# A change to a kernel

A Trainium2 kernel in raw Bass. Each change is traced through the code before it is run; then its result is given, and at the end why.

## The inputs

The reference program's inputs, by name, type and shape:

~~~text
L0_attn_x: float32 [1, 2048, 512]
L0_attn_ln1_g: float32 [512]
L0_attn_ln1_b: float32 [512]
L0_attn_ln2_g: float32 [512]
L0_attn_ln2_b: float32 [512]
L0_attn_tm_decay: float32 [512]
L0_attn_tm_first: float32 [512]
L0_attn_tm_mk: float32 [1, 1, 512]
L0_attn_tm_mv: float32 [1, 1, 512]
L0_attn_tm_mr: float32 [1, 1, 512]
L0_attn_Wk: float32 [512, 512]
L0_attn_Wv: float32 [512, 512]
L0_attn_Wr: float32 [512, 512]
L0_attn_Wo: float32 [512, 512]
L0_attn_cm_mk: float32 [1, 1, 512]
L0_attn_cm_mr: float32 [1, 1, 512]
L0_attn_Wkey: float32 [2048, 512]
L0_attn_Wval: float32 [512, 2048]
L0_attn_Wcr: float32 [512, 512]
L0_ffn_w_gate_up: float32 [4096, 512]
L0_ffn_w_down: float32 [512, 2048]
~~~

## The kernel

This version passes the check below. Parts that the changes do not touch are left out, as marked.

~~~python
from contextlib import ExitStack
import concourse.bass as bass
from concourse import mybir
ALU = mybir.AluOpType
ACT = mybir.ActivationFunctionType
F32 = mybir.dt.float32
F32R = mybir.dt.float32r
P = 128
H = 512
INNER = 2048
TOKENS = 2048
KT = H // P
BT = 512
BLOCKS = TOKENS // BT
SUBS = BT // P
EPS = 1e-5
# ... lines 17 to 32 left out
PAIRS = BLOCKS // 2
KEY_UNITS = INNER // (2 * P)
GATE_UNITS = INNER // P
KEYS = PAIRS * KEY_UNITS
UNITS = KEYS + PAIRS * GATE_UNITS
FIRST = (0, KEY_UNITS, KEYS, KEYS + GATE_UNITS)
# ... lines 39 to 45 stand in the diff
A11, A12, A22, S1, S2, S3, S4 = range(SEVEN)
B11, B21, B22, T4, T1, T2, T3 = range(SEVEN)
MADE_ORDER = (B11, T3, T2, B21, T1, T4, B22)
def stage_of(u):
    return max(n for n in range(STAGE_COUNT) if FIRST[n] <= u)
def stage_start(u):
    return u in FIRST
def is_key(u):
    return u < KEYS
def chunk_of(u):
# ... lines 56 to 67 stand in the diff
    g, b = divmod(h, 2)
# ... lines 69 to 77 stand in the diff
    x_blocks = x.rearrange("o (b s p) h -> (o b) p s h", p=P, s=SUBS)
    out_blocks = out.rearrange("o (b s p) h -> (o b) p s h", p=P, s=SUBS)
    with ExitStack() as ctx:
        def sb(name, shape, dt=F32):
            return ctx.enter_context(nc.sbuf_tensor(name, shape, dt))
        def sem(name):
            return ctx.enter_context(nc.semaphore(name))
        ident = sb("ident", [P, P])
# ... lines 86 to 88 left out
        moments = sb("moments", [P, SUBS, 6])
        stats1 = sb("stats1", [P, BLOCKS, SUBS, 2])
        stats2 = sb("stats2", [P, SUBS, 2])
        var_eps = sb("var_eps", [P, 2, SUBS])
        rstd1 = sb("rstd1", [P, BLOCKS, 2, SUBS])
        rstd2 = sb("rstd2", [P, SUBS])
        minus_half = sb("minus_half", [P, 2, SUBS])
        TILE = 4 * BT
        AT_OPERAND = 0
        AT_WEIGHTS = AT_OPERAND + BLOCKS * KT * 2 * TILE
        AT_FEAT = AT_WEIGHTS + 16 * 2 * TILE
        AT_RESID = AT_FEAT + 4 * KT * BLOCKS * (1 + BT)
# ... lines 101 to 106 left out
        def at(name, offset, shape, dt=F32):
            return nc.alloc_sbuf_tensor_at(name, shape, dt, offset=base + offset)
# ... lines 109 to 111 left out
        resid = at("resid", AT_RESID, [P, BLOCKS, SUBS, H])
        made = at("made", AT_MADE, [P, RING, BT])
        staging = at("staging", AT_STAGING, [P, STAGES, 512])
        e2 = at("e2", AT_E2, [P, BT])
        ROW = 2 * TILE
        LEFT = 2 * SEVEN * HALF * 4
        combo = at("combo", AT_OPERAND, [P, SEVEN, 2, 2, BT], F32R)
        raw = [at("raw0", AT_OPERAND + SEVEN * 4 * TILE, [P, KT, BT]),
               at("raw1", AT_WEIGHTS + 12 * ROW, [P, KT, BT])]
        quart = at("quart", AT_WEIGHTS + 14 * ROW, [P, 2 * QUARTERS, HALF])
        left = [at("left0", AT_WEIGHTS + 8 * ROW, [P, 2, SEVEN, HALF], F32R),
                at("left1", AT_WEIGHTS, [P, 2, SEVEN, HALF], F32R)]
# ... lines 124 to 131 stand in the diff
        bank = [ctx.enter_context(nc.psum_tensor(f"bank{i}", [P, 512], F32)) for i in range(8)]
        A, B = bank[:4], bank[4:]
# ... lines 134 to 139 stand in the diff
            return early(item) if item < EARLY else staging[:, item % STAGES, :]
        def token_tile(b, s):
            return feat[:, s, b, 1:1 + BT]
        def place(kind, b, k, part):
            if kind == "cr" and b == BLOCKS - 1:
                return last_cr[:, k, part, :]
            if kind == "cr":
                return weights[:, (ROW_K, ROW_V)[b % 2] + k, part, :]
            return operand[:, slot_of(kind, b), k, part, :]
        def combined(c, k):
            return {B11: raw[0][:, k, :], T2: raw[0][:, k, :], B21: raw[0][:, k + 2, :], T4: raw[0][:, k + 2, :],
                    T1: raw[1][:, k, :], B22: raw[1][:, k + 2, :], T3: extra[:, k, :]}[c]
        def made_at(n):
            return made[:, n % RING, :]
# ... lines 154 to 159 left out
        x1_kept = [sem(f"x1_kept{b}") for b in range(BLOCKS)]
        gate_kept = [sem(f"gate_kept{b}") for b in range(BLOCKS)]
# ... lines 162 to 165 left out
        ln_moments, ln_stats, ln_var = sem("ln_moments"), sem("ln_stats"), sem("ln_var")
        ln_rstd, half_set = sem("ln_rstd"), sem("half_set")
# ... lines 168 to 174 left out
        g_e2, g_done = sem("g_e2"), sem("g_done")
        xn_ready, o_psum, x1_ready = sem("xn_ready"), sem("o_psum"), sem("x1_ready")
        z2_ready, t2_psum, h2_ready = sem("z2_ready"), sem("t2_psum"), sem("h2_ready")
# ... lines 178 to 183 stand in the diff
        p1, p2, p3, p4, p5, p6, p7 = (sem(f"product{n}") for n in range(1, 8))
        x_copied, seventh_copied = sem("x_copied"), sem("seventh_copied")
        z_seeded, v_summed = sem("z_seeded"), sem("v_summed")
        silu_done, gated = sem("silu_done"), sem("gated")
# ... lines 188 to 194 stand in the diff
        def silu_by(u, n):
            return (4 * u if is_key(u) else 4 * KEYS + 2 * (u - KEYS)) + n + 1
        KEY_TILES = ((0, 0), (0, 1), (1, 1), (1, 0))
        block = ctx.enter_context(nc.Block())
        @block.sync
        def _(sp):
            def load(item, source):
                if item >= EARLY + STAGES:
                    sp.wait_ge(item_done, item - STAGES + 1)
                sp.dma_start(staging[:, item % STAGES, :], source).then_inc(staged[item % STAGES], 16)
            def load_early(items):
                for item in items:
                    sp.dma_start(early(item), wts[item]).then_inc(early_loaded[item], 16)
            def load_x_again(b):
                sp.wait_ge(op_made, operand_at("v", b) + KT)
                sp.dma_start(feat[:, :, b, 1:1 + BT], x_blocks[b]).then_inc(x_again[b], 16)
            def keep_x1(b):
                sp.wait_ge(x_onto[b], 16)
                sp.dma_start(kept_x1[b], resid[:, b]).then_inc(x1_kept[b], 16)
            def keep_gate(b):
                sp.wait_ge(sr_ready, SUBS * (b + 1))
                sp.dma_start(kept_gate[b], feat[:, :, b % 2, 1:1 + BT]).then_inc(gate_kept[b], 16)
            def load_quart(u):
# ... lines 218 to 227 stand in the diff
                        sp.wait_ge(cr_psum, SUBS * BLOCKS)
                    else:
                        sp.wait_ge(right_lo, t - 1)
                    n = t % (2 * KEY_UNITS) if t < 2 * KEYS else 2 * KEY_UNITS + (t - 2 * KEYS) % GATE_UNITS
                    sp.dma_start(tall_staged[t % 2][:], tall[n]).then_inc(tall_loaded[t % 2], 16)
# ... lines 233 to 245 stand in the diff
            sp.dma_start(ident[:], identity).then_inc(ident_loaded, 16)
            load_early(range(ITEM_R, ITEM_K))
            sp.dma_start(resid[:, 1], x_blocks[1]).then_inc(x_loaded[0], 16)
            load_early(range(ITEM_K, ITEM_V))
            for b in range(2, BLOCKS):
                sp.dma_start(resid[:, b], x_blocks[b]).then_inc(x_loaded[b - 1], 16)
# ... lines 252 to 263 left out
            keep_gate(1)
            keep_x1(3)
            keep_gate(2)
# ... lines 267 to 289 stand in the diff
            def three_passes(acc, left, right, first, last):
                pe.matmul(acc, left(0), right(0), start=first, stop=False)
                pe.matmul(acc, left(0), right(1), start=False, stop=False)
                return pe.matmul(acc, left(1), right(0), start=False, stop=last)
            def product(acc, u, a, c, fresh):
                if stage_start(u):
                    pe.wait_ge(combo_lo, 2 * (SEVEN * stage_of(u) + MADE_ORDER.index(c) + 1))
                wts_of = left[u % 2]
                for k in range(2):
                    hi, lo = (wts_of[:, part, a, k * P:(k + 1) * P] for part in range(2))
                    pe.matmul(acc[:], hi, combo[:, c, k, 0, :], start=fresh and k == 0, stop=False, skip_group_check=True)
                    pe.matmul(acc[:], hi, combo[:, c, k, 1, :], start=False, stop=False, skip_group_check=True)
                    mm = pe.matmul(acc[:], lo, combo[:, c, k, 0, :], start=False, stop=k == 1, skip_group_check=True)
                return mm
            def features(kind, b, item, row, banks, done, bank_free, by_operand, between=None):
                def weight(j, k, part):
                    return weights[:, row + k, part, j * P:(j + 1) * P]
                if by_operand:
                    for k in range(KT):
# ... lines 309 to 316 left out
                        for j in range(KT):
                            mm = pe.matmul(banks[j][:], weight(j, k, 0), place(kind, b, k, 1), start=False,
# ... lines 319 to 323 left out
                else:
                    for j in range(KT):
                        bank_free(j)
                        for k in range(KT):
# ... lines 328 to 330 left out
                            mm = three_passes(banks[j][:], lambda p: weight(j, k, p),
                                              lambda p: place(kind, b, k, p), k == 0, k == KT - 1)
                        mm.then_inc(done, 1)
            def tokens(kind, b, item, row, done, bank_free):
                for s in range(SUBS):
                    bank_free(s)
                    for k in range(KT):
# ... lines 338 to 340 left out
                        mm = three_passes(B[s][:], lambda p: place(kind, b, k, p)[:, s * P:(s + 1) * P],
                                          lambda p: weights[:, row + k, p, :], k == 0, k == KT - 1)
                    mm.then_inc(done, 1)
            def transposes(source, banks, done, bank_free):
                for k in range(KT):
                    bank_free(k)
                    for s in range(SUBS):
                        mm = pe.transpose(banks[k][:, s * P:(s + 1) * P], source(s)[:, k * P:(k + 1) * P], ident[:])
                    mm.then_inc(done, 1)
            def first_norm1():
                for s in range(SUBS):
                    pe.wait_ge(z1_ready, s + 1)
                    for k in range(KT):
                        mm = pe.transpose(A[k][:, s * P:(s + 1) * P], resid[:, 0, s, k * P:(k + 1) * P], ident[:])
# ... lines 355 to 384 left out
            def norm2(b):
# ... lines 386 to 391 left out
                transposes(lambda s: token_tile(b, s), A, t2_psum, bank_free)
            def channel_receptance(b):
                def bank_free(s):
                    if b:
                        pe.wait_ge(sr_ready, SUBS * (b - 1) + s + 1)
# ... lines 397 to 405 stand in the diff
                after = [j for j in range(BLOCKS) if NORM3_AFTER[j] <= n < NORM3_AFTER[j] + SUBS]
                if after:
                    pe.wait_ge(t3_kept, SUBS * after[0] + s + 1)
                elif n >= SUBS:
                    pe.wait_ge(added, n - SUBS + 1)
# ... lines 411 to 417 stand in the diff
                for s in range(SUBS):
# ... lines 419 to 439 stand in the diff
                    pe.wait_ge(silu_done, silu_by(u - 1, 2))
                else:
                    pe.wait_ge(gated, 2 * (u - KEYS))
                product(V, u, S3, T3, True).then_inc(p7, 1)
                some(0)
                pe.wait_ge(x_copied, u + 1)
                product(Y, u, S2, T2, False).then_inc(p6, 1)
                product(X, u, A12, B21, False).then_inc(p2, 1)
                some(1)
                pe.wait_ge(z_seeded, u + 1)
                product(Y, u, S1, T1, False).then_inc(p5, 1)
                some(2)
                product(Z, u, A22, T4, False).then_inc(p4, 1)
                pe.wait_ge(v_summed, u + 1)
                product(Y, u, S4, B22, False).then_inc(p3, 1)
# ... lines 455 to 476 left out
            channel_receptance(1)
            norm2(3)
            channel_receptance(2)
# ... lines 480 to 488 stand in the diff
                act.wait_ge(staged[parity], 8 * (item - parity) + (16 - 8 * EARLY))
                act.activation(weights[:, row, 0, :], staging[:, parity, :], ACT.Copy).then_inc(w_hi, 1)
            def early_hi(item, row):
                for k in range(KT):
                    act.wait_ge(early_loaded[item + k], 16)
                    act.activation(weights[:, row + k, 0, :], early(item + k), ACT.Copy).then_inc(w_hi, 1)
# ... lines 495 to 497 left out
            def operand_hi(kind, b, k):
                n = operand_at(kind, b) + k
                act.wait_ge(op_made, n + 1)
                act.activation(place(kind, b, k, 0), made[:, n % RING, :], ACT.Copy).then_inc(op_hi, 1)
# ... lines 502 to 560 left out
            def rest_of_ck(b):
# ... lines 562 to 566 left out
                else:
                    act.wait_ge(combo_lo, 2 * SEVEN)
                for k in range(KT):
                    act.activation(raw[b % 2][:, k, :], feat[:, k, b, 0:BT], ACT.Copy,
                                   scale=rest[:, MIXES["ck"], k:k + 1]).then_inc(ck_rest, 1)
            def channel_receptance(b):
# ... lines 573 to 576 left out
                else:
                    act.wait_ge(gate_kept[b - 2], 16)
                for s in range(SUBS):
                    act.wait_ge(cr_psum, SUBS * b + s + 1)
# ... lines 581 to 594 stand in the diff
                    g, i = t // 2, t % 2
                    act.wait_ge(tall_loaded[i], 16 * (g + 1))
                    if g >= 2:
                        act.wait_ge(out_psum, 2 * SUBS * (g - 1))
                    else:
                        act.wait_ge(cr_psum, SUBS * BLOCKS)
                    act.activation(right[:, g % 2, i, 0, :], tall_staged[i][:], ACT.Copy).then_inc(right_hi, 1)
            def combo_hi_of(stage, c):
                if stage:
                    act.wait_ge(used[c], FIRST[stage])
                else:
                    act.wait_ge(o_psum, SUBS * BLOCKS)
                if c in (T1, T2, T3, T4):
                    act.wait_ge(t_made, 8 * stage + 2 * ((T3, T1, T2, T4).index(c) + 1))
                elif stage < 2:
                    act.wait_ge(ck_made, 2 * KT * (stage + 1))
                else:
                    act.wait_ge(t3_kept, 2 * SUBS * (stage - 1))
# ... lines 613 to 621 stand in the diff
                if u:
                    act.wait_ge(inner_lo, tile - RING + 1)
                else:
                    act.wait_ge(op_lo, OPERANDS)
                act.activation(made_at(tile), source[:], ACT.Silu).then_inc(silu_done, 1)
                if u == 0 and n == 0:
                    act.wait_ge(ck_made, KT * BLOCKS)
                    act.wait_ge(gate_kept[BLOCKS - 2], 16)
                    act.wait_ge(gate_kept[BLOCKS - 1], 16)
                act.wait_ge(silu_done, tile + 1)
                inner_hi_tile(tile, 2 * u + b, i)
            def gate_tile(u, b, source):
                tile = 4 * KEYS + 2 * (u - KEYS) + b
                act.wait_ge(inner_lo, tile - RING + 1)
                act.activation(made_at(tile), source[:], ACT.Silu).then_inc(silu_done, 1)
            def gated_hi(u):
                for b in range(2):
                    n = 2 * (u - KEYS) + b
# ... lines 640 to 648 stand in the diff
                after = stage_of(u + 1) if u + 1 < UNITS and stage_start(u + 1) else None
                act.wait_ge(p1, u + 1)
                if u:
                    act.wait_ge(silu_done, silu_by(u - 1, 3 if is_key(u - 1) else 1))
                else:
                    act.wait_ge(sr_ready, SUBS * BLOCKS)
                act.activation(Y[:], X[:], ACT.Copy).then_inc(x_copied, 1)
                if after is not None:
                    combo_hi_of(after, B11)
# ... lines 658 to 660 left out
                act.activation(seventh[:], V[:], ACT.Copy).then_inc(seventh_copied, 1)
                if u == 0:
                    rest_of_ck(2)
                if u > KEYS:
# ... lines 665 to 684 stand in the diff
                if is_key(u):
                    act.wait_ge(p4, u + 1)
# ... lines 687 to 689 left out
                act.wait_ge(p3, u + 1)
                if is_key(u):
# ... lines 692 to 694 left out
                if after is not None:
# ... lines 696 to 756 left out
        def _(dve):
# ... lines 758 to 784 left out
            def norm_stats(n, tile_of, stats, again=False):
                for s in range(SUBS):
                    dve.bn_stats(moments[:, s, :], tile_of(s)).then_inc(ln_moments, 1)
                for s in range(SUBS):
                    dve.wait_ge(ln_moments, SUBS * n + s + 1)
                    dve.bn_aggr(stats[:, s, :], moments[:, s, :]).then_inc(ln_stats, 1)
                dve.wait_ge(ln_stats, SUBS * (n + 1))
                if again:
                    var_of_both(stats[:, :, 1], slice(None), ln_var)
                else:
                    dve.tensor_scalar(var_eps[:, 0], stats[:, :, 1], EPS, None, ALU.add).then_inc(ln_var, 1)
# ... lines 796 to 861 left out
            def output(b, tiles=range(SUBS)):
                for s in tiles:
                    dve.wait_ge(o_psum, SUBS * b + s + 1)
                    dve.wait_ge(xn_ready, SUBS * b + s + 1)
                    dve.tensor_tensor(resid[:, b, s, :], B[s][:], resid[:, b, s, :], ALU.add).then_inc(x1_ready, 1)
# ... lines 867 to 869 left out
            def norm2(b):
                dve.wait_ge(ln_rstd, BLOCKS + b)
                for s in range(SUBS):
                    dve.tensor_scalar(token_tile(b, s), resid[:, b, s, :], stats2[:, s, 0:1], rstd2[:, s:s + 1],
                                      ALU.subtract, ALU.mult).then_inc(z2_ready, 1)
            def mix_cr(b):
                n = operand_at("cr", b)
                for k in range(KT):
                    dve.wait_ge(cr_rest, KT * b + k + 1)
                    tile = made[:, (n + k) % RING, :]
                    dve.scalar_tensor_tensor(out=tile, in0=feat[:, k, b, 1:1 + BT],
                                             scalar=vec[:, 5 + MIXES["cr"], k:k + 1], in1=tile,
                                             op0=ALU.mult, op1=ALU.add).then_inc(op_made, 1)
            def mix_ck(b):
                for k in range(KT):
                    dve.wait_ge(ck_rest, KT * b + k + 1)
                    tile = raw[b % 2][:, k, :]
                    dve.scalar_tensor_tensor(out=tile, in0=feat[:, k, b, 1:1 + BT],
# ... lines 888 to 899 stand in the diff
                    dve.wait_ge(item_done, ITEMS)
                if stage < 2:
                    dve.wait_ge(ck_made, 2 * KT * (stage + 1))
                else:
                    dve.wait_ge(t3_kept, 2 * SUBS * (stage - 1))
                for k in range(2):
                    dve.tensor_tensor(combined(T3, k), raw[1][:, k + 2, :], raw[1][:, k, :],
                                      ALU.subtract).then_inc(t_made, 1)
                for k in range(2):
                    dve.tensor_tensor(raw[1][:, k, :], raw[1][:, k, :], raw[0][:, k, :],
                                      ALU.subtract).then_inc(t_made, 1)
            def combo_lo_of(stage, c):
                for k in range(2):
                    dve.wait_ge(combo_hi, 2 * (SEVEN * stage + MADE_ORDER.index(c)) + k + 1)
                    dve.tensor_tensor(combo[:, c, k, 1, :], combined(c, k), combo[:, c, k, 0, :].bitcast(F32),
                                      ALU.subtract).then_inc(combo_lo, 1)
            def make_t2(stage):
                dve.wait_ge(combo_lo, 2 * (SEVEN * stage + MADE_ORDER.index(B11) + 1))
                dve.wait_ge(t_made, 8 * stage + 4)
                for k in range(2):
                    dve.tensor_tensor(raw[0][:, k, :], raw[1][:, k + 2, :], raw[1][:, k, :],
                                      ALU.subtract).then_inc(t_made, 1)
            def make_t4(stage):
                dve.wait_ge(combo_lo, 2 * (SEVEN * stage + MADE_ORDER.index(B21) + 1))
                dve.wait_ge(t_made, 8 * stage + 6)
# ... lines 925 to 932 stand in the diff
                    dve.wait_ge(x1_kept[b], 16)
# ... lines 934 to 955 stand in the diff
                if u == 0:
                    dve.wait_ge(sr_ready, SUBS * BLOCKS)
                elif is_key(u - 1):
                    dve.wait_ge(silu_done, silu_by(u - 1, 1))
                dve.tensor_tensor(Z[:], Y[:], seventh[:], ALU.add).then_inc(z_seeded, 1)
            def sum_v(u):
                dve.wait_ge(p5, u + 1)
                dve.tensor_tensor(V[:], Y[:], seventh[:], ALU.add).then_inc(v_summed, 1)
            def gate(u, b):
                n = 2 * (u - KEYS) + b
# ... lines 966 to 969 left out
                    dve.wait_ge(v_summed, u + 1)
                tile = made_at(4 * KEYS + n)
# ... lines 972 to 1021 stand in the diff
            first_norm1()
            constants()
# ... lines 1024 to 1073 left out
            right_sums(0)
            combo_lo_of(0, B11)
            make_t2(0)
            combo_lo_of(0, T3)
            edge(3, h2_ready)
            mix_cr(3)
            combo_lo_of(0, T2)
            combo_lo_of(0, B21)
            make_t4(0)
            combo_lo_of(0, T1)
            combo_lo_of(0, T4)
# ... lines 1085 to 1093 stand in the diff
                pool.tensor_tensor(weights[:, row, 1, :], raw, weights[:, row, 0, :].bitcast(F32),
                                   ALU.subtract).then_inc(item_done, 1)
            def matrix_lo(item, row, rows=range(KT)):
# ... lines 1097 to 1099 left out
            def x_added(b):
                pool.wait_ge(z2_ready, SUBS * (b + 1))
                pool.dma_start(resid[:, b], x_blocks[b], accum_op=ALU.add).then_inc(x_onto[b], 16)
            def operand_lo(kind, b, tiles=range(KT)):
                n = operand_at(kind, b)
                for k in tiles:
                    pool.wait_ge(op_hi, n + k + 1)
                    pool.tensor_tensor(place(kind, b, k, 1), made[:, (n + k) % RING, :],
                                       place(kind, b, k, 0).bitcast(F32), ALU.subtract).then_inc(op_lo, 1)
            def first_norm1():
                for s in range(SUBS):
                    pool.wait_ge(first_var, 2 * (s + 1))
                    pool.tensor_tensor(rstd1[:, 0, :, s], var_eps[:, :, s], minus_half[:, :, s],
                                       ALU.pow).then_inc(first_rstd, 1)
            def norm1(b):
                pool.wait_ge(ln_var, 2 * b)
                pool.tensor_tensor(rstd1[:, b], var_eps[:], minus_half[:], ALU.pow).then_inc(ln_rstd, 1)
            def norm(n):
# ... lines 1118 to 1127 stand in the diff
                    pool.wait_ge(right_hi, t + 1)
                    pool.tensor_tensor(right[:, g % 2, i, 1, :], tall_staged[i][:],
# ... lines 1130 to 1150 stand in the diff
                        inner_lo_tile(4 * u + n, 2 * u + KEY_TILES[n][0], KEY_TILES[n][1])
            pool.memset(minus_half[:], -0.5).then_inc(half_set, 1)
# ... lines 1153 to 1195 left out
def kernel(**inputs):
# ... lines 1197 to 1206 left out
    pieces = []
# ... lines 1208 to 1211 left out
    wide = [quarters(w_key[n * HALF:n * HALF + P], w_key[n * HALF + P:(n + 1) * HALF]) for n in range(KEY_UNITS)]
# ... lines 1213 to 1230 left out
~~~

## The check

Each version is built for the chip and then run in the instruction-level simulator with its race detector on. The run must end, and the outputs must be finite and agree with the reference within bounds. A version can fail by a data race, a semaphore race, a deadlock, NaN or inf, wrong values, a read of memory that it has not written, or a refusal by the build. The simulator fills memory that was never written with NaN and refuses most reads of bytes that still belong to an earlier tile. The race detector takes semaphore waits and drains, with what follows from them, as order. Queue order serves between TensorE's matmuls and transposes, except in the row-tile case below; on another engine it does not order a compute instruction's write after an earlier compute instruction's read, whatever the distance. It also counts as data races, when nothing orders them, two engines on one PSUM bank and 32-partition quadrant, reads included; two matmuls from different row tiles of one tiling mode into one bank and quadrant; and two Pool instructions in which different Q7 cores both read or both write the same 16 partitions, the cores being counted from each operand's start partition. A wait on an engine's compute instruction covers its earlier compute instructions. Most reads of SBUF or PSUM bytes last written under another tensor's name are refused, padding included.

## Change 1, to the kernel above

~~~diff
--- before.py
+++ after.py
@@ -39,7 +39,6 @@
 STAGE_COUNT = len(FIRST)
 CHUNKS = 2 * KEYS
 HALVES = 2 * CHUNKS
-TAIL = (HALVES - 2, HALVES - 1)
 SEVEN = 7
 HALF = 2 * P
 QUARTERS = 4
@@ -56,12 +55,18 @@
     return u if u < KEYS else KEYS + (u - KEYS) // 2
 def pair_of_chunk(g):
     return (g // KEY_UNITS) % 2 if g < KEYS else (g - KEYS) // KEY_UNITS
-def halves_in(u):
-    if u == 0:
-        return ()
+LAG = SUBS // 2
+def tiles_until(u):
     if u < KEYS:
-        return (2 * (u - 1), 2 * (u - 1) + 1)
-    return (u + KEYS - 2,)
+        return 2 * SUBS * u
+    return SUBS * (u + KEYS - 1) - LAG
+def tiles_in(u, slot):
+    first, last = (tiles_until(u - 1), tiles_until(u)) if u else (0, 0)
+    if u == KEYS:
+        return (first + slot // 2,) if slot % 2 == 0 else ()
+    share = (last - first) // 4
+    return tuple(range(first + share * slot, first + share * (slot + 1)))
+TILES = SUBS * HALVES
 def block_of_half(h):
     return 2 * pair_of_chunk(h // 2) + h % 2
 def inner_tiles_by(h):
@@ -69,9 +74,20 @@
     if g < KEYS:
         return 4 * g + 2 * b + 2
     return 4 * KEYS + 4 * (g - KEYS) + 2 + b + 1
-FIN_UNIT = (KEY_UNITS + 1, KEY_UNITS + 4, KEYS + 1, KEYS + 5)
-NORM3_UNIT = tuple(u + 2 for u in FIN_UNIT)
-NORM3_AFTER = tuple(SUBS * (halves_in(u)[-1] + 1) for u in NORM3_UNIT)
+FIN_UNIT = (KEY_UNITS + 1, KEY_UNITS + 3, KEYS + 3, KEYS + 7)
+NORM3_UNIT = tuple(u + 3 for u in FIN_UNIT)
+NORM3_AFTER = tuple(tiles_until(u) for u in NORM3_UNIT)
+SUMS_UNIT = (None, 4, KEYS - 1, FIRST[3] - 4)
+FRESH = tuple(u for u in range(UNITS) if stage_of(u) % 2 == 0)
+def is_fresh(u):
+    return stage_of(u) % 2 == 0
+def fresh_until(u):
+    return len([f for f in FRESH if f < u])
+def weights_of(u):
+    return u % KEY_UNITS if is_key(u) else KEY_UNITS + (u - KEYS) % GATE_UNITS
+def same_parity(us, u):
+    return len([f for f in us if f <= u and f % 2 == u % 2])
+CACHED = tuple(u for u in range(UNITS) if not is_fresh(u))
 VECTORS = ["ln1_g", "ln1_b", "ln2_g", "ln2_b", "tm_first", "tm_mr", "tm_mk", "tm_mv", "cm_mr", "cm_mk"]
 MIXES = {"r": 0, "k": 1, "v": 2, "cr": 3, "ck": 4}
 def build(nc, x, wts, wide, tall, vectors, identity, out):
@@ -124,8 +140,8 @@
         tall_staged = [at("tall_staged0", AT_WEIGHTS + 8 * ROW + LEFT, [P, H]),
                        at("tall_staged1", AT_WEIGHTS + LEFT, [P, H])]
         right = at("right", AT_WEIGHTS + 4 * ROW, [P, 2, 2, 2, H], F32R)
-        inner = at("inner", AT_FEAT, [P, 3, 2, 2, BT], F32R)
-        fin = at("fin", AT_FEAT + 12 * TILE, [P, SUBS, H])
+        inner = at("inner", AT_FEAT, [P, 4, 2, 2, BT], F32R)
+        fin = raw
         last_cr = at("last_cr", AT_RESID, [P, KT, 2, BT], F32R)
         extra = staging
         seventh = e2
@@ -134,6 +150,8 @@
         X, Y, V, Z = B
         kept = nc.dram_tensor("kept", (2, BLOCKS, P, SUBS, H), F32, kind="Internal").ap()
         kept_gate, kept_x1 = kept[0], kept[1]
+        kept_left = nc.dram_tensor("kept_left", (KEY_UNITS + GATE_UNITS, P, 2, SEVEN, HALF), F32,
+                                   kind="Internal").ap()
         def early(item):
             return feat[:, item % KT, 2 + item // KT, 1:1 + BT]
         def landing(item):
@@ -178,6 +196,8 @@
         cr_psum, sr_ready = sem("cr_psum"), sem("sr_ready")
         quart_loaded, sums_done = sem("quart_loaded"), sem("sums_done")
         left_hi, left_lo = sem("left_hi"), sem("left_lo")
+        left_kept = [sem(f"left_kept{n}") for n in range(2)]
+        left_loaded = [[sem(f"left_loaded{n}_{part}") for part in range(2)] for n in range(2)]
         tall_loaded = [sem(f"tall_loaded{n}") for n in range(2)]
         right_hi, right_lo = sem("right_hi"), sem("right_lo")
         t_made, combo_hi, combo_lo = sem("t_made"), sem("combo_hi"), sem("combo_lo")
@@ -188,7 +208,7 @@
         inner_hi, inner_lo = sem("inner_hi"), sem("inner_lo")
         out_psum, added = sem("out_psum"), sem("added")
         fin_loaded = [sem(f"fin_loaded{n}") for n in range(2)]
-        x2_gated, x2_made = sem("x2_gated"), sem("x2_made")
+        x2_gated, x2_made, x2_moments = sem("x2_gated"), sem("x2_made"), sem("x2_moments")
         z3_ready, t3_psum, t3_kept = sem("z3_ready"), sem("t3_psum"), sem("t3_kept")
         out_stored = sem("out_stored")
         used = {B11: p1, T3: p7, T2: p6, B21: p2, T1: p5, T4: p4, B22: p3}
@@ -218,10 +238,12 @@
                 if u == 0:
                     sp.wait_ge(o_psum, SUBS * BLOCKS)
                 else:
-                    sp.wait_ge(left_lo, 2 * u)
-                    sp.wait_ge(left_hi, 2 * u)
-                n = u % KEY_UNITS if is_key(u) else KEY_UNITS + (u - KEYS) % GATE_UNITS
-                sp.dma_start(quart[:, 0:QUARTERS, :], wide[n]).then_inc(quart_loaded, 16)
+                    sp.wait_ge(left_lo, 2 * fresh_until(u))
+                    sp.wait_ge(left_hi, 2 * fresh_until(u))
+                sp.dma_start(quart[:, 0:QUARTERS, :], wide[weights_of(u)]).then_inc(quart_loaded, 16)
+            def keep_left(u):
+                sp.wait_ge(left_lo, 2 * (fresh_until(u) + 1))
+                sp.dma_start(kept_left[weights_of(u)], left[u % 2][:].bitcast(F32)).then_inc(left_kept[u % 2], 16)
             def load_tall(u):
                 for t in (2 * u, 2 * u + 1) if is_key(u) else (KEYS + u,):
                     if t < 2:
@@ -233,13 +255,10 @@
             def load_fin(j, s):
                 if s >= 2:
                     sp.wait_ge(x2_made, SUBS * j + s - 1)
-                elif j:
-                    sp.wait_ge(t3_psum, SUBS * j)
-                else:
-                    sp.wait_ge(x1_kept[0], 16)
-                    sp.wait_ge(gate_kept[BLOCKS - 1], 16)
-                sp.dma_start(fin[:, 2 * (s % 2), :], kept_gate[j][:, s, :]).then_inc(fin_loaded[s % 2], 16)
-                sp.dma_start(fin[:, 2 * (s % 2) + 1, :], kept_x1[j][:, s, :]).then_inc(fin_loaded[s % 2], 16)
+                else:
+                    sp.wait_ge(combo_lo, 2 * SEVEN * (2 + j // 2))
+                sp.dma_start(fin[j % 2][:, 2 * (s % 2), :], kept_gate[j][:, s, :]).then_inc(fin_loaded[s % 2], 16)
+                sp.dma_start(fin[j % 2][:, 2 * (s % 2) + 1, :], kept_x1[j][:, s, :]).then_inc(fin_loaded[s % 2], 16)
             for n in range(SUBS):
                 sp.dma_start(resid[:, 0, n], x_blocks[0][:, n, :]).then_inc(x_first[n], 16)
             sp.dma_start(vec[:], vectors).then_inc(vec_loaded, 16)
@@ -267,23 +286,29 @@
             load_quart(1)
             keep_gate(3)
             load_tall(0)
+            keep_left(0)
             for u in range(1, UNITS):
                 load_tall(u)
-                if u + 1 < UNITS:
+                if u + 1 in FRESH:
                     load_quart(u + 1)
+                if u in FRESH:
+                    keep_left(u)
                 for j in range(BLOCKS):
+                    if u == FIN_UNIT[j] - 1:
+                        load_fin(j, 0)
+                        load_fin(j, 1)
                     if u == FIN_UNIT[j]:
-                        for s in range(SUBS):
-                            load_fin(j, s)
+                        load_fin(j, 2)
+                        load_fin(j, 3)
                 if u == FIRST[3] + 4:
                     for b in range(2):
                         sp.wait_ge(added, SUBS * (2 * (KEYS + KEY_UNITS)))
                         sp.dma_start(out_blocks[b], resid[:, b]).then_inc(out_stored, 16)
-            for h in TAIL:
-                for s in range(SUBS):
-                    sp.wait_ge(added, SUBS * h + s + 1)
-                    sp.dma_start(out_blocks[block_of_half(h)][:, s, :],
-                                 resid[:, block_of_half(h), s]).then_inc(out_stored, 16)
+            for n in range(TILES - 2 * SUBS, TILES):
+                h, s = divmod(n, SUBS)
+                sp.wait_ge(added, n + 1)
+                sp.dma_start(out_blocks[block_of_half(h)][:, s, :],
+                             resid[:, block_of_half(h), s]).then_inc(out_stored, 16)
             sp.wait_ge(out_stored, 16 * (2 + 2 * SUBS))
         @block.tensor
         def _(pe):
@@ -397,9 +422,9 @@
                     else:
                         pe.wait_ge(x1_ready, SUBS * (BLOCKS - 1) + s + 1)
                 tokens("cr", b, ITEM_CR, ROW_CR, cr_psum, bank_free)
-            def out_half(h, s):
+            def out_tile(n):
+                h, s = divmod(n, SUBS)
                 g = h // 2
-                n = SUBS * h + s
                 if s == 0:
                     pe.wait_ge(inner_lo, inner_tiles_by(h))
                     pe.wait_ge(right_lo, 2 * g + 2)
@@ -411,7 +436,7 @@
                 else:
                     pe.wait_ge(h2_ready, KT * BLOCKS)
                 for i in range(2):
-                    mm = three_passes(A[s][:], lambda p: inner[:, h % 3, i, p, s * P:(s + 1) * P],
+                    mm = three_passes(A[s][:], lambda p: inner[:, h % 4, i, p, s * P:(s + 1) * P],
                                       lambda p: right[:, g % 2, i, p, :], i == 0, i == 1)
                 mm.then_inc(out_psum, 1)
             def norm3(j):
@@ -419,21 +444,24 @@
                     pe.wait_ge(z3_ready, SUBS * j + s + 1)
                     pe.wait_ge(added, NORM3_AFTER[j] - SUBS + s + 1)
                     for k in range(KT):
-                        mm = pe.transpose(A[s][:, k * P:(k + 1) * P], fin[:, s, k * P:(k + 1) * P], ident[:])
+                        mm = pe.transpose(A[s][:, k * P:(k + 1) * P], fin[j % 2][:, s, k * P:(k + 1) * P], ident[:])
                     mm.then_inc(t3_psum, 1)
             def unit(u):
-                pieces = [(h, s) for h in halves_in(u) for s in range(SUBS)]
-                share = len(pieces) // 4
-                def some(n):
-                    for h, s in pieces[share * n:share * (n + 1)]:
-                        out_half(h, s)
-                pe.wait_ge(left_lo, 2 * u + 1)
+                def some(slot):
+                    for n in tiles_in(u, slot):
+                        out_tile(n)
+                def left_there(part):
+                    if u in FRESH:
+                        pe.wait_ge(left_lo, 2 * fresh_until(u) + part + 1)
+                    else:
+                        pe.wait_ge(left_loaded[u % 2][part], 16 * same_parity(CACHED, u))
+                left_there(0)
                 if u:
                     pe.wait_ge(silu_done, silu_by(u - 1, 0))
                 else:
                     pe.wait_ge(sr_ready, SUBS * (BLOCKS - 1) + 1)
                 product(X, u, A11, B11, True).then_inc(p1, 1)
-                pe.wait_ge(left_lo, 2 * u + 2)
+                left_there(1)
                 if u == 0:
                     pe.wait_ge(sr_ready, SUBS * (BLOCKS - 1) + 3)
                 elif is_key(u - 1):
@@ -480,9 +508,8 @@
             channel_receptance(3)
             for u in range(UNITS):
                 unit(u)
-            for h in TAIL:
-                for s in range(SUBS):
-                    out_half(h, s)
+            for n in range(tiles_until(UNITS - 1), TILES):
+                out_tile(n)
         @block.scalar
         def _(act):
             def weight_hi(item, row, parity):
@@ -581,14 +608,16 @@
                     act.activation(token_tile(b % 2, s), B[s][:], ACT.Sigmoid).then_inc(sr_ready, 1)
             def unit_left_hi(u, part):
                 if part == 0:
-                    act.wait_ge(quart_loaded, 16 * (u + 1))
+                    act.wait_ge(quart_loaded, 16 * (fresh_until(u) + 1))
                     if u >= 2:
                         act.wait_ge(p3, u - 1)
                     else:
                         act.wait_ge(cr_psum, SUBS * (BLOCKS if u else 2))
+                    if u - 2 in FRESH:
+                        act.wait_ge(left_kept[u % 2], 16 * same_parity(FRESH, u - 2))
                     act.activation(left[u % 2][:, 0, 0:3, :], quart[:, 1:4, :], ACT.Copy).then_inc(left_hi, 1)
                 else:
-                    act.wait_ge(sums_done, 4 * (u + 1))
+                    act.wait_ge(sums_done, 4 * (fresh_until(u) + 1))
                     act.activation(left[u % 2][:, 0, 3:7, :], quart[:, 4:8, :], ACT.Copy).then_inc(left_hi, 1)
             def unit_right_hi(u):
                 for t in (2 * u, 2 * u + 1) if is_key(u) else (KEYS + u,):
@@ -613,9 +642,9 @@
                 for k in range(2):
                     act.activation(combo[:, c, k, 0, :], combined(c, k), ACT.Copy).then_inc(combo_hi, 1)
             def inner_hi_tile(n, h, i):
-                if h >= 3:
-                    act.wait_ge(out_psum, SUBS * (h - 2))
-                act.activation(inner[:, h % 3, i, 0, :], made_at(n), ACT.Copy).then_inc(inner_hi, 1)
+                if h >= 4:
+                    act.wait_ge(out_psum, SUBS * (h - 3))
+                act.activation(inner[:, h % 4, i, 0, :], made_at(n), ACT.Copy).then_inc(inner_hi, 1)
             def key_tile(u, n, source):
                 tile = 4 * u + n
                 b, i = KEY_TILES[n]
@@ -640,9 +669,8 @@
                     act.wait_ge(gated, n + 1)
                     inner_hi_tile(4 * KEYS + n, 2 * chunk_of(u) + b, u % 2)
             def norm3(j):
-                act.wait_ge(combo_lo, 2 * SEVEN * (2 + j // 2))
+                act.wait_ge(t3_psum, SUBS * (j + 1))
                 for s in range(SUBS):
-                    act.wait_ge(t3_psum, SUBS * j + s + 1)
                     act.activation(raw[j % 2][:, :, s * P:(s + 1) * P], A[s][:].rearrange("p (k t) -> p k t", k=KT),
                                    ACT.Copy).then_inc(t3_kept, 1)
             def unit(u):
@@ -665,20 +693,22 @@
                     gated_hi(u - 1)
                 if after is not None:
                     combo_hi_of(after, T3)
-                if u + 1 < UNITS:
+                if u + 1 in FRESH:
                     unit_left_hi(u + 1, 0)
-                unit_right_hi(u)
+                if is_key(u):
+                    unit_right_hi(u)
                 if after is not None:
                     combo_hi_of(after, T2)
                 if u == 0:
                     rest_of_ck(3)
-                if u + 1 < UNITS:
+                if u + 1 in FRESH:
                     unit_left_hi(u + 1, 1)
                 act.wait_ge(p2, u + 1)
                 if is_key(u):
                     key_tile(u, 0, X)
                 else:
                     gate_tile(u, 0, X)
+                    unit_right_hi(u)
                 if after is not None:
                     combo_hi_of(after, B21)
                     combo_hi_of(after, T1)
@@ -888,12 +918,13 @@
                                              scalar=vec[:, 5 + MIXES["ck"], k:k + 1], in1=tile,
                                              op0=ALU.mult, op1=ALU.add).then_inc(ck_made, 1)
             def sums(u):
-                dve.wait_ge(quart_loaded, 16 * (u + 1))
+                done = 4 * fresh_until(u)
+                dve.wait_ge(quart_loaded, 16 * (fresh_until(u) + 1))
                 dve.tensor_tensor(quart[:, 4, :], quart[:, 0, :], quart[:, 3, :], ALU.add).then_inc(sums_done, 1)
                 dve.tensor_tensor(quart[:, 6, :], quart[:, 1, :], quart[:, 0, :], ALU.subtract).then_inc(sums_done, 1)
-                dve.wait_ge(sums_done, 4 * u + 1)
+                dve.wait_ge(sums_done, done + 1)
                 dve.tensor_tensor(quart[:, 5, :], quart[:, 4, :], quart[:, 1, :], ALU.subtract).then_inc(sums_done, 1)
-                dve.wait_ge(sums_done, 4 * u + 3)
+                dve.wait_ge(sums_done, done + 3)
                 dve.tensor_tensor(quart[:, 7, :], quart[:, 2, :], quart[:, 5, :], ALU.subtract).then_inc(sums_done, 1)
             def right_sums(stage):
                 if stage == 0:
@@ -925,8 +956,9 @@
                 for k in range(2):
                     dve.tensor_tensor(raw[0][:, k + 2, :], raw[0][:, k + 2, :], raw[0][:, k, :],
                                       ALU.subtract).then_inc(t_made, 1)
-            def accumulate(h, s):
-                n, b = SUBS * h + s, block_of_half(h)
+            def accumulate(n):
+                h, s = divmod(n, SUBS)
+                b = block_of_half(h)
                 dve.wait_ge(out_psum, n + 1)
                 tile = resid[:, b, s, :]
                 if h // 2 in FIRST[:2]:
@@ -934,22 +966,39 @@
                     dve.tensor_copy(tile, A[s][:]).then_inc(added, 1)
                 else:
                     dve.tensor_tensor(tile, A[s][:], tile, ALU.add).then_inc(added, 1)
-            def make_x2(j, tiles):
-                for s in tiles:
-                    tile = resid[:, j, s, :]
-                    dve.wait_ge(fin_loaded[s % 2], 32 * (2 * j + s // 2 + 1))
-                    dve.wait_ge(added, SUBS * (2 * KEY_UNITS * (j // 2 + 1) - 2 + j % 2) + s + 1)
-                    dve.tensor_tensor(tile, tile, fin[:, 2 * (s % 2), :], ALU.mult).then_inc(x2_gated, 1)
-                    dve.wait_ge(x2_gated, SUBS * j + s + 1)
-                    dve.tensor_tensor(tile, tile, fin[:, 2 * (s % 2) + 1, :], ALU.add).then_inc(x2_made, 1)
-            def norm3_stats(j):
+            def make_x2(j, s):
+                tile = resid[:, j, s, :]
+                dve.wait_ge(fin_loaded[s % 2], 32 * (2 * j + s // 2 + 1))
+                dve.wait_ge(added, SUBS * (2 * KEY_UNITS * (j // 2 + 1) - 2 + j % 2) + s + 1)
+                dve.tensor_tensor(tile, tile, fin[j % 2][:, 2 * (s % 2), :], ALU.mult).then_inc(x2_gated, 1)
+                dve.wait_ge(x2_gated, SUBS * j + s + 1)
+                dve.tensor_tensor(tile, tile, fin[j % 2][:, 2 * (s % 2) + 1, :], ALU.add).then_inc(x2_made, 1)
+            def x2_sums(j, s):
+                dve.wait_ge(x2_made, SUBS * j + s + 1)
+                dve.bn_stats(moments[:, s, :], resid[:, j, s, :]).then_inc(x2_moments, 1)
+            def x2_stats(j):
+                for s in range(SUBS):
+                    dve.wait_ge(x2_moments, SUBS * j + s + 1)
+                    dve.bn_aggr(stats2[:, s, :], moments[:, s, :]).then_inc(ln_stats, 1)
+                dve.wait_ge(ln_stats, SUBS * (2 * BLOCKS + j + 1))
+                dve.tensor_scalar(var_eps[:, 0], stats2[:, :, 1], EPS, None, ALU.add).then_inc(ln_var, 1)
+            def norm3(j, s):
+                dve.wait_ge(ln_rstd, 2 * BLOCKS + j)
                 dve.wait_ge(x2_made, SUBS * (j + 1))
-                norm_stats(2 * BLOCKS + j, lambda s: resid[:, j, s, :], stats2)
-            def norm3(j):
-                dve.wait_ge(ln_rstd, 2 * BLOCKS + j)
-                for s in range(SUBS):
-                    dve.tensor_scalar(fin[:, s, :], resid[:, j, s, :], stats2[:, s, 0:1], rstd2[:, s:s + 1],
-                                      ALU.subtract, ALU.mult).then_inc(z3_ready, 1)
+                dve.tensor_scalar(fin[j % 2][:, s, :], resid[:, j, s, :], stats2[:, s, 0:1], rstd2[:, s:s + 1],
+                                  ALU.subtract, ALU.mult).then_inc(z3_ready, 1)
+            def last_norm(u, slot):
+                for j in range(BLOCKS):
+                    piece = 2 * (u - FIN_UNIT[j]) + slot
+                    if 0 <= piece < SUBS:
+                        make_x2(j, piece)
+                    if 0 < piece <= SUBS:
+                        x2_sums(j, piece - 1)
+                    if piece == SUBS:
+                        x2_stats(j)
+                    if SUBS < piece <= SUBS + 2:
+                        norm3(j, 2 * (piece - SUBS - 1))
+                        norm3(j, 2 * (piece - SUBS - 1) + 1)
             def seed(u):
                 dve.wait_ge(p6, u + 1)
                 dve.wait_ge(seventh_copied, u + 1)
@@ -972,50 +1021,43 @@
                 dve.tensor_tensor(tile, (Z, V)[b][:], tile, ALU.mult).then_inc(gated, 1)
             def unit(u):
                 after = stage_of(u + 1) if u + 1 < UNITS and stage_start(u + 1) else None
-                pieces = [(h, s) for h in halves_in(u) for s in range(SUBS)]
-                share = len(pieces) // 4
-                def some(n):
-                    for h, s in pieces[share * n:share * (n + 1)]:
-                        accumulate(h, s)
-                if after is not None:
-                    right_sums(after)
+                def some(slot):
+                    for n in tiles_in(u, slot):
+                        accumulate(n)
                 some(0)
+                if u == SUMS_UNIT[2]:
+                    right_sums(2)
                 if after is not None:
                     combo_lo_of(after, B11)
-                    make_t2(after)
                 seed(u)
                 if u == 0:
                     mix_ck(2)
-                if u + 1 < UNITS:
+                if u + 1 in FRESH:
                     sums(u + 1)
                 if after is not None:
-                    combo_lo_of(after, T3)
-                for j in range(BLOCKS):
-                    if u == FIN_UNIT[j]:
-                        make_x2(j, (0, 1))
-                    if u == FIN_UNIT[j] + 1:
-                        norm3_stats(j)
+                    make_t2(after)
+                last_norm(u, 0)
                 some(1)
                 if after is not None:
-                    combo_lo_of(after, T2)
+                    combo_lo_of(after, T3)
                 sum_v(u)
                 if u == 0:
                     mix_ck(3)
+                for stage in (1, 3):
+                    if u == SUMS_UNIT[stage]:
+                        right_sums(stage)
                 some(2)
-                for j in range(BLOCKS):
-                    if u == FIN_UNIT[j]:
-                        make_x2(j, (2, 3))
-                    if u == FIN_UNIT[j] + 1:
-                        norm3(j)
+                last_norm(u, 1)
                 if after is not None:
+                    combo_lo_of(after, T2)
                     combo_lo_of(after, B21)
                     make_t4(after)
-                    combo_lo_of(after, T1)
                 if not is_key(u):
                     gate(u, 0)
                     gate(u, 1)
                 some(3)
                 if after is not None:
+                    combo_lo_of(after, T1)
                     combo_lo_of(after, T4)
                     combo_lo_of(after, B22)
             first_token()
@@ -1085,9 +1127,8 @@
             combo_lo_of(0, B22)
             for u in range(UNITS):
                 unit(u)
-            for h in TAIL:
-                for s in range(SUBS):
-                    accumulate(h, s)
+            for n in range(tiles_until(UNITS - 1), TILES):
+                accumulate(n)
         @block.gpsimd
         def _(pool):
             def weight_lo(row, raw):
@@ -1118,10 +1159,19 @@
                 pool.wait_ge(ln_var, BLOCKS + n - 1)
                 pool.tensor_tensor(rstd2[:], var_eps[:, 0], minus_half[:, 0], ALU.pow).then_inc(ln_rstd, 1)
             def unit_left_lo(u, part):
-                pool.wait_ge(left_hi, 2 * u + part + 1)
-                a, q = ((slice(0, 3), slice(1, 4)), (slice(3, 7), slice(4, 8)))[part]
-                pool.tensor_tensor(left[u % 2][:, 1, a, :], quart[:, q, :], left[u % 2][:, 0, a, :].bitcast(F32),
-                                   ALU.subtract).then_inc(left_lo, 1)
+                pool.wait_ge(left_hi, 2 * fresh_until(u) + part + 1)
+                for a in ((0, 1), (2,)) if part == 0 else ((3, 4), (5, 6)):
+                    n = len(a)
+                    lo = pool.tensor_tensor(left[u % 2][:, 1, a[0]:a[0] + n, :], quart[:, a[0] + 1:a[0] + 1 + n, :],
+                                            left[u % 2][:, 0, a[0]:a[0] + n, :].bitcast(F32), ALU.subtract)
+                lo.then_inc(left_lo, 1)
+            def load_left(u):
+                if u - 2 in FRESH:
+                    pool.wait_ge(left_kept[u % 2], 16 * same_parity(FRESH, u))
+                pool.wait_ge(p3, u - 1)
+                for part, a in ((0, slice(0, 3)), (1, slice(3, SEVEN))):
+                    pool.dma_start(left[u % 2][:, :, a, :],
+                                   kept_left[weights_of(u)][:, :, a, :]).then_inc(left_loaded[u % 2][part], 16)
             def unit_right_lo(u):
                 for t in (2 * u, 2 * u + 1) if is_key(u) else (KEYS + u,):
                     g, i = t // 2, t % 2
@@ -1130,21 +1180,26 @@
                                        right[:, g % 2, i, 0, :].bitcast(F32), ALU.subtract).then_inc(right_lo, 1)
             def inner_lo_tile(n, h, i):
                 pool.wait_ge(inner_hi, n + 1)
-                pool.tensor_tensor(inner[:, h % 3, i, 1, :], made_at(n), inner[:, h % 3, i, 0, :].bitcast(F32),
+                pool.tensor_tensor(inner[:, h % 4, i, 1, :], made_at(n), inner[:, h % 4, i, 0, :].bitcast(F32),
                                    ALU.subtract).then_inc(inner_lo, 1)
             def gated_lo(u):
                 for b in range(2):
                     inner_lo_tile(4 * KEYS + 2 * (u - KEYS) + b, 2 * chunk_of(u) + b, u % 2)
             def unit(u):
+                if u + 1 in CACHED:
+                    load_left(u + 1)
                 if u > KEYS:
                     gated_lo(u - 1)
-                if u + 1 < UNITS:
+                if u + 1 in FRESH:
                     unit_left_lo(u + 1, 0)
-                unit_right_lo(u)
-                if u + 1 < UNITS:
+                if is_key(u):
+                    unit_right_lo(u)
+                if u + 1 in FRESH:
                     unit_left_lo(u + 1, 1)
+                if not is_key(u):
+                    unit_right_lo(u)
                 for j in range(BLOCKS):
-                    if u == FIN_UNIT[j] + 1:
+                    if u == FIN_UNIT[j] + 2:
                         norm(2 * BLOCKS + j)
                 if is_key(u):
                     for n in range(4):
~~~

### Trace

1. Hunks in order.
- Helpers: `halves_in`/`TAIL` go; `tiles_until`, `tiles_in`, `LAG=2`, new `FIN_UNIT`, `NORM3_UNIT`, `NORM3_AFTER`, `SUMS_UNIT`, `FRESH`, `CACHED` come.
- `inner` gets 4 slots; `fin` becomes `raw`; DRAM `kept_left`; sems `left_kept`, `left_loaded`, `x2_moments`.
- SP: `load_quart` only for fresh units, `keep_left`, `load_fin` split over two units, tail by tile.
- PE: `out_tile(n)`, `norm3` from `fin[j % 2]`, `left_there`.
- ACT: `left_kept` wait, `inner` modulo 4, `unit_right_hi` moved in gate units, `norm3` waits all `t3_psum`.
- DVE: `sums` counts, `accumulate(n)`, `last_norm`, moved `right_sums` and combos.
- Pool: `unit_left_lo` in two pieces, `load_left`, `norm` one unit later.

2. Constants. KEY_UNITS=8, GATE_UNITS=16, KEYS=16, UNITS=48, FIRST=(0,8,16,32), HALVES=64, TILES=256. `tiles_until`: u=1 gives 8, u=15 gives 120, u=16 gives 122, u=17 gives 126, u=47 gives 246. Unit 1 runs 0..7, two a slot; unit 16 runs 120 (slot 0) and 121 (slot 2); unit 17 runs 122..125; the tail runs 246..255. Every tile is issued once, by PE and DVE alike.

3. Space. `inner` is 4·2·2·512·4 = 32768 bytes per partition; the feat region is 4·4·4·513 = 32832. It fits, and `fin` no longer needs a place behind it.

4. Cached weights. FRESH is 0..7 and 16..31. `load_left(8)`: 6 is in FRESH, so the wait is `left_kept[0]` ≥ 16·4, exactly the keeps of 0,2,4,6. It then waits `p3` ≥ 7, which covers unit 6, the last reader of `left[0]`. `load_left(10)` has no `left_kept` wait but needs `p3` ≥ 9; unit 8 waited for both `left_loaded[0]` parts, so two loads never share an in-flight semaphore. `load_left(32)`: 4+8 = 12 keeps, value 192, reachable. `unit_left_hi(2)` waits `left_kept[0]` ≥ 16 before overwriting what `keep_left(0)` reads. `load_quart(16)` waits `left_lo` ≥ 16 and `left_hi` ≥ 16, the totals of eight fresh units.

5. Split Pool subtraction: only the second piece increments. A wait on it covers the earlier one; both start at partition 0, so each core keeps its own partitions.

6. Does the delayed output deadlock with `right`? Unit 18, t=34, g=17 waits `out_psum` ≥ 128, that is tile 127, issued in PE slot 1 of unit 18. ACT now waits for it after `gate_tile(u, 0, X)`, which needs `p2` and `inner_lo` ≥ 65, and PE needs nothing later from ACT before tile 127. No cycle shows. `inner` half 34, converted in unit 19, waits `out_psum` ≥ 4·31 = 124, reached by unit 17.

7. `fin = raw`. For j=0 `load_fin` waits `combo_lo` ≥ 28, reached in unit 7; for j=2 it waits 42, reached in unit 15. Pieces s=2,3 wait for `x2_made` of s=0,1. `norm3(j, s)` on DVE overwrites the landing rows only after `x2_made` ≥ 4(j+1). ACT writes `raw[j % 2]` only after `t3_psum` ≥ 4(j+1), when all PE reads of `fin` are done. `right_sums(2)` in unit 15 asks for `t3_kept` ≥ 8, supplied after unit 14's transposes. The exact ACT call place is not printed.

8. `moments`, `stats2` for j=0 and 1: j=0 aggregates in unit 11 slot 0 and waits on `ln_stats`; j=1 writes `moments` from unit 11 slot 1. Pool `norm` runs in unit 11, as the DVE wait on `ln_rstd` there needs.

9. PE `norm3` and its banks. `NORM3_UNIT` = (12, 14, 22, 26), so `NORM3_AFTER` = (96, 112, 4·37−2 = 146, 4·41−2 = 162). The wait is `pe.wait_ge(added, NORM3_AFTER[j] - SUBS + s + 1)`, then transposes write `A[s]`. For j=0: s=0 waits 93, and tile 92 (bank A[0]) is the last before 96. Right for j=0,1. For j=2: s=0 waits `added` ≥ 143, i.e. tile 142. But tile 142 is in A[2]; the last tile in A[0] is 144, whose accumulate makes `added` 145. s=1 waits 144, while A[1]'s last tile is 145, needing 146. The formula assumed a multiple of 4, and LAG broke that.

10. Does another wait close it? Unit 22 holds tiles 142..145 in slots 0..3. `z3_ready` for j=2 comes from DVE `last_norm`: piece 5 is unit 21 slot 1, piece 6 is unit 22 slot 0, executed before `some(1)` of unit 22. So all four `z3_ready` values precede the accumulates of 144 (`some(2)`) and 145 (`some(3)`). `v_summed` ≥ 23 is produced by `sum_v(22)`, before `some(2)`. `out_tile(145)` has s=1 and waits `added` ≥ 142. The start of unit 23 asks for `gated` ≥ 14, which DVE raises before `some(3)`: even there tile 145 stays uncovered. The call of PE `norm3` is in left-out lines, but `NORM3_AFTER` and the `t3_kept` waits on n = 146..149 place it between tiles 145 and 146. Tile 146 is the first of unit 23, and DVE's first later signals come after it.

11. Thus PE may transpose into A[1] while DVE runs `dve.tensor_tensor(tile, A[s][:], tile, ALU.add)` for tile 145. PE reaches it four short transposes after `out_tile(145)` if the call follows directly. That is both an unordered overwrite and two engines on one bank and quadrant, which the Trainium skill's PSUM page calls a collision, reads included. j=3 (162) repeats it: waits 159 and 160 against needs of 161 and 162.

12. Return direction: tile 146 (s=2) waits `t3_kept` ≥ 11, tile 148 waits ≥ 9; each bank of A is matched there, so only the `added` side is misaligned.

13. Ranking. No deadlock, space problem or stale read was found before unit 22. The forecast is a data race on PSUM banks A[0]/A[1] in unit 22 between the PE transposes of `norm3(2)` and DVE accumulates of tiles 144/145. The remaining doubt is an ordering wait in the unprinted end of PE's `unit`.

Verdict before the run: it fails with a data race (chance of passing: 8 in 100).

### Result

The version failed with a semaphore race.

~~~text
SemaphoreRace: DVE (I-9400) waits for semaphore $207 fin_loaded0 >= 64, which can be met by SP (I-219) (incremented it to 48), SP (I-220) (incremented it to 64) and also by SP (I-229) (incremented it to 80), SP (I-230) (incremented it to 96): on hardware the wait may pass after either.
~~~

## Trying a fix

DVE's `fin_loaded0 >= 64` is `make_x2(0, 2)`: 32·(0+1+1). SP I-219/220 are `load_fin(0, 2)`, reaching 64; I-229/230 are `load_fin(1, 0)`, reaching 96. The change issues the latter in iteration 10 behind only `combo_lo` ≥ 28, met in unit 7, while `make_x2(0, 2)` waits in DVE unit 10. The replaced `t3_psum` wait had ordered blocks. The repair must order each next-block load after the matching wait: `x2_made` ≥ 4j+s−1, giving 3 and 4 for j=1; it covers `fin_loaded1` and j=3 too. Separately, steps 9 to 11 hold: with `NORM3_AFTER` 146 and 162, A[0] and A[1] need `added` two counts beyond three-short waits, namely 145/146 and 161/162. The wait must name each bank's last tile.

~~~diff
--- before.py
+++ after.py
@@ -254,7 +254,7 @@
                     sp.dma_start(tall_staged[t % 2][:], tall[n]).then_inc(tall_loaded[t % 2], 16)
             def load_fin(j, s):
-                if s >= 2:
+                if j or s >= 2:
                     sp.wait_ge(x2_made, SUBS * j + s - 1)
-                else:
+                if s < 2:
                     sp.wait_ge(combo_lo, 2 * SEVEN * (2 + j // 2))
                 sp.dma_start(fin[j % 2][:, 2 * (s % 2), :], kept_gate[j][:, s, :]).then_inc(fin_loaded[s % 2], 16)
@@ -443,5 +443,5 @@
                 for s in range(SUBS):
                     pe.wait_ge(z3_ready, SUBS * j + s + 1)
-                    pe.wait_ge(added, NORM3_AFTER[j] - SUBS + s + 1)
+                    pe.wait_ge(added, NORM3_AFTER[j] - (NORM3_AFTER[j] - 1 - s) % SUBS)
                     for k in range(KT):
                         mm = pe.transpose(A[s][:, k * P:(k + 1) * P], fin[j % 2][:, s, k * P:(k + 1) * P], ident[:])
~~~

SP now holds each of `load_fin(1, 0)` and `load_fin(1, 1)` until DVE has passed the matching wait of unit 10; DVE's slots there need only loads already issued, so no cycle shows. The bank formula gives 145, 146, 143, 144 for 146 and leaves 96 and 112 as before; DVE reaches 146 in its slot 3, which needs nothing after the PE transposes. The main risk is a further fault in ordering that rests on unprinted lines. Chance of passing: 72 in 100.

The patched version passed the check.

The run confirms the two hunks together; neither was tested alone, so the one in PE `norm3` is not proven, and the patched version was not run on a chip. The `load_fin` hunk cures the race, giving up overlap: block 1's loads wait for block 0, and `load_tall(11)` queues behind. A separate pair of `fin_loaded` semaphores for each `fin[j % 2]`, with the counts recomputed, would also serve; `left_loaded` is laid out that way. Counted from `NORM3_AFTER`, only A[0]'s wait is three short and A[1]'s is two short; each is two below what its bank needs. "Behind only `combo_lo`" is true of the waits in that call of `load_fin` alone: SP passes others before it, `x2_made` ≥ 2 and `right_lo` ≥ 20 among them, but none of these follows DVE's wait for 64.

## Why change 1 failed

A count proves that a load has landed only if every increment that it does not count is ordered after the wait, or after the increments that it does count. The increments of `load_fin(1, 0)` were ordered after neither. Before the change, `sp.wait_ge(t3_psum, SUBS * j)` kept the next block's copies back, since it follows all of the previous block's `make_x2`.

A chip could be harmed: the Trainium skill's DMA page says two DMAs in flight on one semaphore can fill a count early, so `fin[0]` may be read before it has landed.

The trace in hindsight. Step 7 took up `load_fin` and closed on "Pieces s=2,3 wait for `x2_made` of s=0,1". It checked the buffer bytes but never ran the `fin_loaded` counts, and step 1 did not list the removed wait on `t3_psum`. Separate `raw` buffers were taken to be enough. Step 4 had made exactly this check for `left_loaded`. Writing each increment of `fin_loaded0` beside the wait, with SP iteration 10 against DVE unit 10, would have shown the race.

Step 13 placed the first failure in unit 22, and its remaining doubt looked only there.

The arithmetic of steps 9 to 11 recounts correctly. It is a likely second fault, but no run reported it, and where PE calls `norm3` is not printed. The patched version does not have it, since its wait names the last tile in each bank.

To carry over. When DMA loads are moved earlier into alternate buffers and an old wait is dropped, list every increment of their shared completion semaphore. Check that each increment which a wait does not count is ordered after that wait, or after the increments that it counts. Two loads in flight together may share a semaphore if the wait counts both, as the two copies of one `load_fin` do; if a wait must prove that one has landed without the other, they need separate semaphores.
